# A change to a kernel

A Trainium2 kernel in raw Bass. Each change is traced through the code before it is run; then its result is given, and at the end why.

## The inputs

The reference program's inputs, by name, type and shape:

~~~text
x: float32 [6250, 256]
src: int32 [200000]
dst: int32 [200000]
L0_gnn_W: float32 [3, 256, 256]
L0_gnn_al: float32 [3, 8, 32]
L0_gnn_ar: float32 [3, 8, 32]
L0_gnn_b: float32 [3, 256]
L0_mix_Wq: float32 [256, 256]
L0_mix_Wkv: float32 [512, 256]
L0_mix_Wproj: float32 [256, 256]
L0_mix_bproj: float32 [256]
L0_ffn_gamma: float32 [256]
L0_ffn_beta: float32 [256]
L0_ffn_Wr: float32 [256, 8]
L0_ffn_br: float32 [8]
L0_ffn_W1: float32 [8, 256, 512]
L0_ffn_b1: float32 [8, 512]
L0_ffn_W2: float32 [8, 512, 256]
L0_ffn_b2: float32 [8, 256]
~~~

## The kernel

This version passes the check below. Parts that the changes do not touch are left out, as marked.

~~~python
import numpy as np
import concourse.bass as bass
from concourse import mybir
from contextlib import ExitStack
F32 = mybir.dt.float32
BF16 = mybir.dt.bfloat16
I32 = mybir.dt.int32
U32 = mybir.dt.uint32
U16 = mybir.dt.uint16
ALU = mybir.AluOpType
ACT = mybir.ActivationFunctionType
AX = mybir.AxisListType
P = 128
# ... lines 14 to 16 left out
H = 8
D = C // H
LAYERS = 3
NT = -(-N // P)
NP = NT * P
CH = 4
SLOT = CH * P
RING = 4
LISTS = 2 * RING
BATCH = 4
HALF = 2
# ... lines 28 to 34 stand in the diff
EP = CELLS * CELL * P
NO_NODE = 65535
SLOTS_MAX = EP // SLOT + LISTS
TOTAL_MAX = NT * SLOTS_MAX
ROUNDS = TOTAL_MAX // P + 9
BIG = 4096
EXT = C + 3 * H
MSG = H * (D + 1)
ROW = MSG + 2 * H
UV = 2 * H
PARTS = 3
# ... lines 46 to 79 left out
def build(nc, a, out):
    es = ExitStack()
    with es:
        def sb(name, shape, dt=F32):
            return es.enter_context(nc.sbuf_tensor(name, shape, dt))
# ... lines 85 to 90 left out
        row_lists = nc.dram_tensor("row_lists", (ROUNDS * P * SLOT * 2,), I32).ap()
        dst_lists = nc.dram_tensor("dst_lists", (ROUNDS * P * SLOT,), U16).ap()
# ... lines 93 to 109 left out
        wr = sb("wr", [P, 2, EXPERTS])
        gb = sb("gb", [P, 4])
        br = sb("br", [P, EXPERTS])
        eler = sb("eler", [P, NT, 3 * H])
        uvb = sb("uvb", [P, NT + 1, PARTS, UV], BF16)
        meta = sb("meta", [P, LISTS, CH, 2], I32)
        dstb = sb("dstb", [P, LISTS, SLOT], U16)
        iota_t = sb("iota_t", [P, P])
# ... lines 118 to 124 stand in the diff
        zb = sb("zb", [P, MSG], BF16)
        ctl = sb("ctl", [1, NT, CTL], I32)
        small = sb("small", [P, 256])
        ismall = sb("ismall", [P, 64], I32)
        bst = sb("bst", [P, 3, 6])
        bag = sb("bag", [P, 3, 2])
        deviate = sb("deviate", [P, 1])[:]
        warm = sb("warm", [P, 2])
        xn = sb("xn", [P, 2, C])
# ... lines 134 to 140 stand in the diff
        d16 = msg[:, 0, :, :].rearrange("p c m -> p (c m)")[:, 0:EP // P // 2].bitcast(U16)
        hit = gat[:, :, :, :].rearrange("p a b c -> p (a b c)")
        kept_rows = hit[:, 0:4 * 2 * SLOT].rearrange("p (j w) -> p j w", j=4)
        list_at = ismall[:, 40:44]
        xnTs = region[:, 0:256].rearrange("p (b n) -> p b n", b=2)
        span_flag = ismall[0:1, 8:9]
        second = msg[:, 1, :, :].rearrange("p c m -> p (c m)")
# ... lines 148 to 150 left out
        uv = region[:, 256:256 + NT * UV].rearrange("p (t w) -> p t w", w=UV)
        neg = region[:, 256:768]
        epos = region[:, 768:1280]
        kq = region[:, 1280:1792]
        vx = region[:, 1792:1792 + C + 1]
        ctxk = region[:, 2060:2060 + 2 * BLK].rearrange("p (b n) -> p b n", b=2)
        ats = region[:, 2316 + 8:2572 + 8]
# ... lines 158 to 163 stand in the diff
        wT = region[0:EXPERTS, 1700:1828]
        mi8 = region[:, 1830:1838].bitcast(U32)
        def by_head(x):
# ... lines 167 to 173 stand in the diff
        ex_p = bank[4][:, 0:CH * H].rearrange("p (c h) -> p c h", h=H)
        turned_p = (bank[6], bank[7]), (bank[0], bank[1])
        first_tp, first_hp = (tp, bank[2]), (bank[4], bank[5])
        bias_p = y_psum[1][:, C:2 * C]
        x_in, k_in, w_in, d_in, late_in, experts_in = map(sem, ("x_in", "k_in", "w_in", "d_in", "late_in", "experts_in"))
        ext_ready, var_ready, std_ready, ctl_ready = map(sem, ("ext_ready", "var_ready", "std_ready", "ctl_ready"))
        step_ready, step_summed = sem("step_ready"), sem("step_summed")
# ... lines 181 to 190 left out
        (meta_in, list_ready, gathered, selT_ready, uv_ready, logit_ready, ex_ready,
         slot_done, tile_first, tile_last, half_ready, agg_done, acc_free) = (
            [sem(f"{n}{l}") for l in range(LAYERS)] for n in (
                "meta_in", "list_ready", "gathered",
                "selT_ready", "uv_ready", "logit_ready", "ex_ready", "slot_done", "tile_first", "tile_last",
# ... lines 196 to 202 left out
        selT_first = sem("selT_first")
# ... lines 204 to 216 left out
        AHEAD = LISTS
        block = es.enter_context(nc.Block())
        def tile_slots(eng, T, columns=(3, 9)):
            row = ctl[0:1, bass.ds(T, 1), columns[0]:columns[1]].rearrange("a b c -> a (b c)")
            _, values = nc.values_load_multi_w_load_instructions(row, engines=[eng.engine], min_val=0, max_val=TOTAL_MAX)
            return values
        def tile_loads(eng, T):
            row = ctl[0:1, bass.ds(T, 1), 0:5].rearrange("a b c -> a (b c)")
            _, values = nc.values_load_multi_w_load_instructions(row, engines=[eng.engine], min_val=0, max_val=EP - SLOT)
            return values
        def ring_rounds(eng):
            return eng.value_load(ctl[0:1, 0:1, 10:11].rearrange("a b c -> a (b c)"), min_val=NT // LISTS, max_val=TOTAL_MAX // LISTS)
# ... lines 229 to 233 left out
        def _(sp):
# ... lines 235 to 251 left out
            sp.dma_start(ctl_d, ismall[0:NT, 16:16 + CTL]).then_inc(ctl_out, 16)
            sp.wait_ge(ctl_out, 16)
            sp.dma_start(ctl[:], ctl_d.rearrange("(a t) c -> a t c", a=1)).then_inc(ctl_in, 16)
            def first_store(T, b):
                sp.wait_ge(xT_ready, T + 1)
                sp.dma_start(xnT_d[bass.ds(T, 1), :, :].rearrange("a p c -> (a p) c"),
                             xT[:, b, :, :].rearrange("p a b -> p (a b)")).then_inc(xT_out[b], 16)
                sp.wait_ge(hp_free[0], T + 3)
                sp.dma_start(table[0][bass.ds(T * P, P), :], hrow[:, b, :]).then_inc(row_out[0][b], 16)
# ... lines 261 to 266 left out
            for l in range(LAYERS):
                def edges_of(g, start, first):
                    return nc.s_assert_within(start + (g - first) * SLOT, 0, EP - SLOT,
                                              skip_runtime_bounds_check_because="a tile's slots end inside the padding")
                with sp.If(exact_asked(sp, l) > 0), sp.Fori(0, NT) as T:
                    start, _, last, shift, first = tile_loads(sp, T)
                    with sp.Fori(first, last + 1) as g:
                        sp.wait_ge(seg_free[l], g + shift)
                        sp.sem_inc(turn_taken, 1)
                        sp.dma_start(meta[:, 0, :, :].rearrange("p c w -> p (c w)"),
                                     a["edges"][bass.ds(2 * edges_of(g, start, first), SLOT * 2)].rearrange("(p f) -> p f", p=P)
                                     ).then_inc(seg_meta[l], 16)
                turned_lists = row_lists.rearrange("(r p k f) -> r p k f", p=P, k=P // BATCH, f=BATCH * CH * 2)
                def load_batch(b):
                    half = (b % 2) * BATCH
                    sp.dma_start(meta[:, bass.ds(half, BATCH), :, :].rearrange("p s c w -> p (s c w)"),
                                 turned_lists[bass.ds(b // (P // BATCH), 1), :, bass.ds(b % (P // BATCH), 1), :].rearrange("r p k f -> p (r k f)")
                                 ).then_inc(meta_in[l], 16)
                    sp.dma_start(dstb[:, bass.ds(half, BATCH), :].rearrange("p s e -> p (s e)"),
                                 dst_lists[bass.ds(b * (BATCH * SLOT), BATCH * SLOT)].rearrange("(a e) -> a e", a=1).to_broadcast([P, BATCH * SLOT])
# ... lines 287 to 303 left out
                with sp.Fori(2 if l == 0 else 1, LISTS // BATCH * rounds + 1) as b:
# ... lines 305 to 311 left out
        def _(pool):
# ... lines 313 to 317 left out
            def fetch_lists(i, j):
                at = bass.IndirectOffsetOnAxis(list_at[:, j:j + 1].bitcast(U32), 0)
                pool.wait_ge(at_written, pool.snap(4 * i + (j + 1)))
                pool.sem_inc(turn_taken, 1)
                pool.indirect_dma_start(kept_rows[:, j, :].bitcast(I32), None, a["edges"].rearrange("(s w) -> s w", w=2 * SLOT), at).then_inc(rows_in, 16)
                pool.indirect_dma_start(dstb[:, j, :], None, dst16_d.rearrange("(s w) -> s w", w=SLOT), at).then_inc(rows_in, 16)
            def keep_destinations(i, j):
                pool.dma_start(dst_lists[bass.ds((4 * i + j) * (P * SLOT), P * SLOT)].rearrange("(p w) -> p w", p=P), dstb[:, j, :]).then_inc(rows_kept, 16)
            def keep_rows(i, j):
                pool.wait_ge(rows_whole, pool.snap(4 * i + (j + 3)))
                pool.sem_inc(turn_taken, 1)
                pool.dma_start(row_lists[bass.ds((4 * i + j) * (P * SLOT * 2), P * SLOT * 2)].rearrange("(p w) -> p w", p=P),
# ... lines 330 to 341 left out
            for l in range(LAYERS):
                def gather_row(m, r, c, s_done):
                    pool.indirect_dma_start(gat[:, r, c, :], None, table[l],
                                            bass.IndirectOffsetOnAxis(meta[:, m, c, 0:1].bitcast(U32), 0)
                                            ).then_inc(s_done, 16)
                def announce(r, turn):
                    pool.wait_ge(slot_in[l][r], 16 * CH * turn)
# ... lines 349 to 352 left out
                with pool.If(exact_asked(pool, l) > 0), pool.Fori(0, NT) as T:
                    shift, first, _, _, last, _ = tile_slots(pool, T)
                    with pool.Fori(first, last + 1) as g:
                        pool.wait_ge(seg_meta[l], 16 * (g + shift))
                        pool.sem_inc(turn_taken, 1)
                        for c in range(CH):
# ... lines 359 to 361 left out
                for c in range(CH):
                    gather_row(1, 1, c, slot_in[l][1])
                with pool.Fori(0, rounds) as i:
                    for j in range(LISTS):
                        m, before, r = (j + 2) % LISTS, (j + 1) % RING, (j + 2) % RING
                        if m % BATCH == 0:
                            pool.wait_ge(list_ready[l], LISTS * i + j + 2)
                            pool.sem_inc(turn_taken, 1)
                        pool.wait_ge(slot_done[l], LISTS * i + (j + 2 + AHEAD - RING))
                        pool.sem_inc(turn_taken, 1)
                        for c in range(CH):
                            gather_row(m, r, c, slot_in[l][r])
                            if c + 2 == CH:
# ... lines 375 to 377 left out
        def _(act):
            def row_copy(T, b, l, turn, psum):
# ... lines 380 to 382 left out
                act.activation(hrow[:, b, MSG:ROW], psum[:, C:C + UV], ACT.Copy)
                act.activation(eler[:, bass.ds(T, 1), :].rearrange("p a c -> p (a c)"), psum[:, C:EXT], ACT.Copy).then_inc(hp_free[l], 1)
# ... lines 385 to 389 left out
            def deviations(T, count, turn):
                act.wait_ge(var_ready, turn)
                act.activation(rstd[:, bass.ds(T, count)], rstd[:, bass.ds(T, count)], ACT.Sqrt).then_inc(std_ready, 1)
# ... lines 393 to 413 left out
            def gelu(T, e):
                act.wait_ge(f_h, EXPERTS * T + e + 1)
                for k in range(HB):
                    last = act.activation(gT[:, e % 2, k, :], bank[5 + e % 2][:, k * P:(k + 1) * P], ACT.Gelu,
# ... lines 418 to 430 left out
            def store_tile(T):
                act.wait_ge(f_acc, T + 1)
                act.wait_ge(f_out, 16 * (T + 2))
                act.dma_start(out[bass.ds(T * P, P), :], yacc[:, bass.ds(T % 2, 1), :].rearrange("p a c -> p (a c)")
                              ).then_inc(f_out, 16)
            for l in range(LAYERS):
# ... lines 437 to 451 left out
                def next_rows(T):
                    row_copy(T, 0, l + 1, T + 1, hp)
                    act.drain()
                    act.dma_start(table[l + 1][bass.ds(T * P, P), :], hrow[:, 0, :]).then_inc(row_out[l + 1][0], 16)
                def pairs(T, after):
                    shift, first, end1, end2, last, _ = tile_slots(act, T)
                    n0, n1, n2, n3 = (act.snap(v + shift) for v in (first, end1, end2, last))
# ... lines 459 to 471 left out
                def store_queries(T):
                    act.wait_ge(kq_ready, T + 1)
                    act.dma_start(qT_d[bass.ds(T, 1), :, :].rearrange("a p c -> (a p) c"), kq[:, C:2 * C]).then_inc(q_out, 16)
                def tile(T, previous):
                    def after(part):
# ... lines 477 to 480 left out
                        if part == 3 and l == 0:
                            act.wait_ge(mix_psum, T + 1)
                            act.wait_ge(mix_free, T + 1)
                            act.activation(vx[:, 0:C], bank[5][:, C:2 * C], ACT.Copy)
                            act.activation(neg[:, 0:C], bank[5][:, 0:C], ACT.Relu, scale=-1.0)
# ... lines 486 to 495 left out
                        if part == 3 and l == 1:
                            act.wait_ge(atT_psum, T + 1)
                            act.activation(ats, bank[7][:, 0:C], ACT.Copy).then_inc(ats_ready, 1)
                    pairs(T, after)
                def experts(part, T, following, done, paired):
# ... lines 501 to 503 left out
                    if part == 1:
                        if done is not None:
                            store_tile(done)
# ... lines 507 to 524 left out
                def last_tile(T, expert, following, done):
                    pairs(T, lambda part: experts(part, expert, following, done, True))
                def load_input(T):
                    act.dma_start(xnTs.rearrange("p b n -> p (b n)"),
                                  xnT_d[bass.ds(T, 1), :, :].rearrange("a p c -> (a p) c")).then_inc(xnT_in, 16)
                def load_queries(T):
                    act.dma_start(qTs.rearrange("p b n -> p (b n)"),
                                  qT_d[bass.ds(T, 1), :, :].rearrange("a p c -> (a p) c")).then_inc(qT_in, 16)
# ... lines 533 to 566 left out
        def _(dve):
            dve_v = nc.vector
            def res_tile(T):
                return res[:, bass.ds(T, 1), :].rearrange("p a c -> p (a c)")
# ... lines 571 to 573 left out
            dve_v.tensor_reduce(lo, dcell, AX.X, ALU.min)
            dve_v.tensor_reduce(hi, dcell, AX.X, ALU.max)
            top = small[:, 64:64 + NT]
            dve_v.tensor_scalar(top, base[:, 0:NT], float(P - 1), None, ALU.add)
# ... lines 578 to 585 left out
            dve_v.tensor_tensor(h1, h1, h2, ALU.mult)
            dve.drain()
            fl = small[:, 128:128 + 2 * NT].rearrange("p (w t) -> p w t", w=2)
            for w, at in ((0, K_CELL), (1, K_CINV)):
                dve_v.tensor_tensor(h2, h1, kc[:, at:at + CELLS].unsqueeze(1).to_broadcast(cells), ALU.mult)
                dve.drain()
                dve_v.tensor_reduce(fl[:, w, :], h2, AX.X, ALU.max)
# ... lines 593 to 596 left out
            dve_v.tensor_reduce(lf[0:NT, 0:1], tp[0:NT, 0:P], AX.X, ALU.max)
            dve_v.tensor_reduce(lf[0:NT, 1:2], tp[0:NT, P:2 * P], AX.X, ALU.max)
            dve.drain()
            dve_v.tensor_scalar(lf[0:NT, 0:1], lf[0:NT, 0:1], 1.0, None, ALU.max)
            dve_v.tensor_scalar(lf[0:NT, 1:2], lf[0:NT, 1:2], -1.0, float(BIG), ALU.mult, ALU.add)
# ... lines 602 to 606 left out
            dve_v.tensor_scalar(d16.rearrange("p (s c q) -> p s c q", c=CH, q=P),
                                dcell.rearrange("p a b -> p (a b)").rearrange("p (s q c) -> p s c q", c=CH, q=P),
                                float(NO_NODE), None, ALU.min).then_inc(d16_ready, 1)
            dve_v.tensor_copy(ismall[0:NT, 0:1], lf[0:NT, 1:2])
            dve_v.tensor_copy(ismall[0:NT, 1:2], lf[0:NT, 2:3])
            dve.drain()
            for at in range(2):
                dve_v.tensor_scalar(ismall[0:NT, 2 + at:3 + at], ismall[0:NT, at:at + 1], SHIFT, None, ALU.logical_shift_right)
            dve.drain()
            span = small[:, 236:256]
            low, high, end, held, rows, share, ring, last = (span[0:NT, at:at + 1] for at in range(8))
            dve_v.tensor_copy(span[0:NT, 0:2], ismall[0:NT, 2:4])
            dve.drain()
            dve_v.tensor_tensor(held, high, low, ALU.subtract)
            dve.drain()
            dve_v.tensor_scalar(held, held, 1.0, float(LEAST), ALU.add, ALU.max)
            dve.drain()
            dve_v.tensor_tensor(end, low, held, ALU.add).then_inc(step_ready, 1)
# ... lines 625 to 629 left out
            dve_v.tensor_tensor(rows, held, share, ALU.subtract).then_inc(step_ready, 1)
            dve.wait_ge(step_summed, 3)
            out_ctl = ismall[0:NT, 16:16 + CTL]
            pairs_before, slots_before, slots_all, share_next = (tp[0:NT, at:at + 1] for at in (260, 261, 264, 268))
            dve_v.tensor_tensor(ring, slots_before, share, ALU.subtract)
            dve_v.tensor_scalar(ismall[0:NT, 4:5], slots_all, -1.0, float(LISTS * TOTAL_MAX + 1), ALU.mult, ALU.add)
            dve_v.tensor_scalar(ismall[0:NT, 5:6], slots_all, float(LISTS - 2), None, ALU.add)
            dve.drain()
            dve_v.tensor_scalar(ismall[0:NT, 4:5], ismall[0:NT, 4:5], LISTS - 1, None, ALU.bitwise_and)
            dve_v.tensor_scalar(out_ctl[:, 10:11], ismall[0:NT, 5:6], LISTS.bit_length() - 1, None, ALU.logical_shift_right)
            dve.drain()
            pad = span[0:NT, 8:9]
            dve_v.tensor_copy(pad, ismall[0:NT, 4:5])
            dve.drain()
            dve_v.tensor_tensor(pad, pad, kc[0:NT, K_LAST:K_LAST + 1], ALU.mult)
            dve.drain()
            dve_v.tensor_tensor(held, held, pad, ALU.add)
# ... lines 647 to 655 stand in the diff
            dve_v.tensor_copy(out_ctl[:, 2:3], last)
            dve_v.tensor_copy(out_ctl[:, 7:8], last)
            dve_v.tensor_tensor(out_ctl[:, 3:4], pairs_before, ring, ALU.subtract)
            dve_v.tensor_scalar(out_ctl[:, 4:5], ring, 1.0, None, ALU.add)
            dve_v.scalar_tensor_tensor(out_ctl[:, 8:9], last, 1.0, share_next, ALU.add, ALU.subtract)
            dve.drain()
            third = span[0:NT, 9:11]
            dve_v.tensor_copy(third, ismall[0:NT, 6:8])
# ... lines 664 to 675 left out
            for src, at in ((albc, C), (arbc, C + UV)):
                for l in range(LAYERS):
                    dve_v.tensor_tensor(hv[:, l], wext[:, l, :, 0:C], src[:, l:l + 1, :].to_broadcast([P, 2, C]), ALU.mult)
                dve.drain()
                dve_v.tensor_reduce(wflat[:, :, at:at + H], hr, AX.X, ALU.add)
                dve.drain()
            dve_v.tensor_scalar(wflat[:, :, C + H:C + UV], wflat[:, :, C:C + H], SLOPE, None, ALU.mult).then_inc(ext_ready, 1)
# ... lines 683 to 688 left out
            out_ctl, low = ismall[0:NT, 16:16 + CTL], small[0:NT, 236:237]
# ... lines 690 to 697 left out
            def find_lists(b, j):
                dve_v.tensor_scalar(below, iota[0:NT, :], begins, None, ALU.is_ge)
                dve.drain()
                dve_v.scalar_tensor_tensor(covers, iota[0:NT, :], ends, below, ALU.is_le, ALU.mult).then_inc(mask_ready, 1)
                dve.drain()
                dve_v.tensor_scalar(small[0:NT, 2:4], small[0:NT, 2:4], -float(P), None, ALU.add)
                dve.wait_ge(offset_ready, b + 1)
                dve.sem_inc(turn_taken, 1)
                dve_v.tensor_tensor(small[:, 6:7], tp[:, 273:274], slot_of, ALU.mult)
                dve.drain()
                dve_v.tensor_tensor(small[:, 6:7], small[:, 6:7], tp[:, 272:273], ALU.add)
                dve_v.tensor_scalar(slot_of, slot_of, float(P), None, ALU.add)
# ... lines 710 to 714 left out
            def whole_rows(i, j):
                dve.wait_ge(rows_turned, dve.snap(4 * i + (j + 1)))
                dve.sem_inc(turn_taken, 1)
                for half in range(2):
                    last = dve_v.tensor_copy(kept_rows[:, j, :].bitcast(I32).rearrange("p (s f) -> p f s", f=2 * CH)[:, half * CH:(half + 1) * CH, :],
                                             turned_p[j % 2][half][:].rearrange("p (f s) -> p f s", f=CH))
# ... lines 721 to 731 left out
            def stats(T, count):
# ... lines 733 to 738 left out
                dve_v.tensor_copy(mv[:, bass.ds(T, count), :], bag[:, 0:count, :])
                dve_v.tensor_scalar(rstd[:, bass.ds(T, count)], bag[:, 0:count, 1], EPS, None, ALU.add).then_inc(var_ready, 1)
            def inverse(T, count, turn):
                dve.wait_ge(std_ready, turn)
                dve.sem_inc(turn_taken, 1)
                dve_v.reciprocal(rstd[:, bass.ds(T, count)], rstd[:, bass.ds(T, count)])
                dve.drain()
            def first(T, b):
                dve.wait_ge(xn_free, T + 1)
                dve_v.tensor_scalar(xn[:, b, :], res_tile(T), mv[:, bass.ds(T, 1), 0:1].rearrange("p a b -> p (a b)"),
                                    rstd[:, bass.ds(T, 1)], ALU.subtract, ALU.mult).then_inc(xn_ready, 1)
# ... lines 750 to 752 left out
            first(0, 0)
            with dve.Fori(0, NT // 2 - 1) as i:
                first(2 * i + 1, 1)
                stats(2 * i + 3, 2)
                first(2 * i + 2, 0)
                inverse(2 * i + 3, 2, i + 2)
            first(NT - 2, 1)
            first(NT - 1, 0)
            def normalise(T):
# ... lines 762 to 764 left out
                dve_v.tensor_scalar(xn[:, 1, :], res_tile(T), bag[:, 0, 0:1], deviate, ALU.subtract, ALU.mult).then_inc(f_xn, 1)
# ... lines 766 to 776 left out
            def weights(T):
# ... lines 778 to 780 left out
                dve_v.tensor_scalar(w12[:, 0:1], t, 0.5, 0.5, ALU.mult, ALU.add)
                dve_v.tensor_scalar(w12[:, 1:2], t, -0.5, 0.5, ALU.mult, ALU.add)
                dve.drain()
                dve_v.tensor_scalar(wf, iota[:, 0:EXPERTS], i8[:, 0:1], w12[:, 0:1], ALU.is_equal, ALU.mult)
                dve_v.tensor_scalar(tmp, iota[:, 0:EXPERTS], i8[:, 1:2], w12[:, 1:2], ALU.is_equal, ALU.mult)
# ... lines 786 to 788 left out
            def out_tile(T):
                return yacc[:, bass.ds(T % 2, 1), :].rearrange("p a c -> p (a c)")
            def gather_expert(T, e):
# ... lines 792 to 794 left out
                dve_v.scalar_tensor_tensor(out_tile(T), y_psum[e % 2][:, 0:C], rt[:, R_W + e:R_W + e + 1],
                                           res_tile(T) if e == 0 else out_tile(T), ALU.mult, ALU.add).then_inc(f_yd, 1)
# ... lines 797 to 821 left out
            def exact_maxima(l):
                dve.sem_inc(seg_free[l], 1)
                with dve.If(exact_asked(dve, l) > 0), dve.Fori(0, NT) as T:
                    shift, first, _, _, last, _ = tile_slots(dve, T)
                    dve_v.memset(seg, LOW)
                    with dve.Fori(first, last + 1) as g:
                        dve.wait_ge(seg_rows[l], 16 * CH * (g + shift))
                        dve_v.tensor_scalar(dl[:], meta[:, 0, :, 1:2].rearrange("p c w -> p (c w)"),
                                            base[:, bass.ds(T, 1)], None, ALU.subtract)
                        dve.drain()
                        for c in range(CH):
                            dve_v.tensor_scalar(sel[:, c, :], iota, dl[:, c:c + 1], LOW, ALU.not_equal, ALU.mult)
                        dve.drain()
                        for c in range(CH):
# ... lines 836 to 842 left out
                    for b in range(2):
                        dve_v.tensor_reduce(small[:, 96 + b * H // 2:96 + (b + 1) * H // 2],
                                            bank[6 + b][:, :].rearrange("p (h e) -> p h e", h=H // 2), AX.X, ALU.max)
                    dve.drain()
                    dve_v.tensor_copy(uv[:, bass.ds(T, 1), 0:H].rearrange("p a h -> p (a h)"), small[:, 96:96 + H])
                    dve.drain()
            def reference_logits(l):
                ext = eler[:, :, :].rearrange("p t c -> p c t")
                dve_v.tensor_reduce(small[:, 0:H], ext[:, 0:H, :], AX.X, ALU.max)
                dve_v.tensor_reduce(small[:, H:2 * H], ext[:, 0:H, :], AX.X, ALU.min)
                dve.drain()
                dve_v.tensor_scalar(small[:, H:2 * H], small[:, H:2 * H], -1.0, None, ALU.mult)
# ... lines 855 to 857 left out
                dve_v.tensor_reduce(small[0:2 * H, 16:17], tp[0:2 * H, 0:P], AX.X, ALU.max)
                dve.drain()
                dve_v.tensor_scalar(small[0:2 * H, 32:48], ident[0:2 * H, 0:2 * H], small[0:2 * H, 16:17], None, ALU.mult)
# ... lines 861 to 868 left out
                dve_v.tensor_reduce(small[:, 88:89], small[:, 80:80 + H], AX.X, ALU.max)
# ... lines 870 to 873 left out
                u, v = uv[:, :, 0:H], uv[:, :, H:UV]
# ... lines 875 to 877 left out
                dve_v.tensor_scalar(v, u, SLOPE, None, ALU.mult)
# ... lines 879 to 883 left out
                dve_v.tensor_scalar(v, er, SLOPE, None, ALU.mult)
# ... lines 885 to 888 left out
                rest = hit[:, 1024:1024 + NT * UV].rearrange("p (t c) -> p t c", c=UV)
                part = [uvb[:, 0:NT, i, :] for i in range(PARTS)]
# ... lines 891 to 900 left out
            for l in range(LAYERS):
# ... lines 902 to 907 left out
                dve.sem_inc(selT_ready[l], AHEAD)
                dve.sem_inc(half_ready[l], AHEAD)
                dve.sem_inc(agg_done[l], 3)
                dve.sem_inc(acc_free[l], 1)
                dve.wait_ge(ctl_in, 16)
                if l == 1:
                    dve.sem_inc(o_free, 1)
# ... lines 915 to 934 stand in the diff
                    dve.drain()
# ... lines 936 to 942 stand in the diff
                        msg[:, bass.ds(n % 2, 1), :, :].rearrange("p a c (h d) -> p (a c) h d", h=H),
                        ex_p.unsqueeze(3).to_broadcast([P, CH, H, D + 1]), 1.0,
                        rows_of(g)[:, :, 0:MSG].rearrange("p c (h d) -> p c h d", h=H), ALU.min, ALU.mult)
                def select(g, n, done):
                    for half, ready in enumerate((half_ready[l], done)):
                        at = half * HALF
                        dve.wait_ge(agg_done[l], dve.snap(2 * n + half))
                        dve_v.tensor_tensor(sel[:, at:at + HALF, :], iota_t[:].unsqueeze(1).to_broadcast([P, HALF, P]),
                                            meta[:, bass.ds(g % LISTS, 1), at:at + HALF, 1:2].rearrange("p a c w -> p (a c) w").to_broadcast([P, HALF, P]),
                                            ALU.is_equal).then_inc(ready, 1)
                xo = xn[:, 0, :]
                def divide(T, n_next):
# ... lines 955 to 959 left out
                    dve_v.tensor_tensor(by_head(xo), by_head(acc[:, 0:MSG])[:, :, 0:D],
                                        rec[:].unsqueeze(2).to_broadcast([P, H, D]), ALU.mult).then_inc(acc_free[l], 1)
                def activate(T):
# ... lines 963 to 965 left out
                    if l + 1 < LAYERS:
                        dve_v.scalar_tensor_tensor(xo, xo, LEAK, xo, ALU.mult, ALU.max).then_inc(xo_ready[l], 1)
                    else:
                        dve_v.tensor_tensor(res_tile(T), res_tile(T), xo, ALU.add)
                        dve.drain()
                        dve_v.bn_stats(bst[:, 0, :], res_tile(T))
                        dve.drain()
                        dve_v.bn_aggr(bag[:, 0, :], bst[:, 0, :])
                        dve.drain()
                        dve_v.tensor_scalar(deviate, bag[:, 0, 1:2], 1.0 + EPS, EPS * EPS, ALU.mult, ALU.add).then_inc(f_var, 1)
# ... lines 976 to 982 stand in the diff
                    if previous is not None:
                        divide(previous, n_first)
                    select(first, n_first, tile_first[l])
                    if l + 1 == LAYERS:
                        end1, end2, last, g_next, unshared = tile_slots(dve, T, (5, 10))
                    if previous is not None:
                        if l + 1 < LAYERS:
# ... lines 990 to 992 left out
                        dve.sem_inc(turn_taken, 1)
                        with dve.Fori(unshared, first + 2):
                            dve.sem_inc(slot_done[l], 1)
                    else:
                        dve.drain()
                        dve.sem_inc(slot_done[l], 1)
                    after(0)
# ... lines 1000 to 1011 stand in the diff
                def attend(T):
                    at_p = bank[5][:, 0:2 * BLK].rearrange("p (b n) -> p b n", b=2)
                    dve.wait_ge(at_psum, T + 1)
                    dve_v.tensor_scalar(den, at_p[:, :, P:BLK], 1e-6, None, ALU.max)
                    dve.drain()
                    dve_v.reciprocal(den, den)
                    dve.drain()
                    dve_v.tensor_tensor(att.rearrange("p (b h d) -> p b h d", b=2, d=D), at_p[:, :, 0:P].rearrange("p b (h d) -> p b h d", d=D),
                                        den.unsqueeze(3).to_broadcast([P, 2, P // D, D]), ALU.mult).then_inc(at_ready, 1)
                def attended(T):
                    dve.wait_ge(o_psum, T + 1)
                    dve_v.tensor_tensor(res_tile(T), res_tile(T), bank[6][:, 0:C], ALU.add).then_inc(o_free, 1)
                def tile(T, previous):
                    def after(part):
                        if l == 0 and part == 4:
# ... lines 1027 to 1029 left out
                            dve_v.tensor_copy(vx[:, C:C + 1], valid[:, bass.ds(T, 1)])
                            dve_v.scalar_tensor_tensor(kq[:, 0:C], bank[5][:, 0:C], 0.0, epos[:, 0:C], ALU.max, ALU.add)
# ... lines 1032 to 1046 left out
                else:
                    dve.wait_ge(experts_in, 16 * LATE)
                    dve.sem_inc(f_yd, 2)
                    def last_tile(T, expert, following, done):
                        def after(part):
                            if part == 0 and done is not None:
                                finish_tile(done)
# ... lines 1054 to 1072 left out
                if l == 0:
                    dve.wait_ge(ctx_done, 1)
                    mask = kc[:, K_MASK:K_MASK + P]
                    for b in range(2):
                        dve_v.tensor_tensor(ctxk[:, b, 0:P], bank[6 + b][:, b * P:(b + 1) * P], mask, ALU.mult)
                        dve_v.tensor_scalar(ctxk[:, b, P:BLK], mask.rearrange("p (h d) -> p h d", d=D)[:, :, 0], bank[6 + b][:, C:C + 1], None, ALU.mult)
# ... lines 1079 to 1081 left out
        def _(pe):
# ... lines 1083 to 1090 left out
            held = small[0:NT, 239:242]
            pe.matmul(tp[0:NT, 260:263], kc[0:NT, K_TRI:K_TRI + NT], held, start=True, stop=True)
            pe.matmul(tp[0:NT, 263:266], ones[0:NT, 0:NT], held, start=True, stop=True)
            pe.matmul(tp[0:NT, 266:269], kc[0:NT, K_NEXT:K_NEXT + NT], held, start=True, stop=True).then_inc(step_summed, 1)
# ... lines 1095 to 1099 left out
            with pe.Fori(0, (ring_rounds(pe) + 65) // 64) as i:
# ... lines 1101 to 1103 left out
                for j in range(4):
                    pe.wait_ge(rows_real, pe.snap(4 * i + (j + 1)))
                    pe.wait_ge(rows_whole, pe.snap(4 * i + (j + 1)))
                    for f in range(2 * CH):
                        last = pe.transpose(turned_p[j % 2][f // CH][:, (f % CH) * P:(f % CH + 1) * P],
                                            kept_rows[:, j, :].rearrange("p (q f) -> p f q", f=2 * CH)[:, f, :], ident)
# ... lines 1110 to 1120 left out
            def first(T, b):
# ... lines 1122 to 1127 left out
            with pe.Fori(0, NT // 2) as i:
                first(2 * i, 0)
                first(2 * i + 1, 1)
# ... lines 1131 to 1145 left out
            def up(e):
                for k in range(HB):
                    for c in range(2):
                        last = pe.matmul(bank[5 + e % 2][:, k * P:(k + 1) * P], w1[:, e, c, k * P:(k + 1) * P],
# ... lines 1150 to 1179 left out
                    down(T, 6)
                    down(T, 7)
                if part == 3 and following is not None:
                    if T is not None:
                        pe.wait_ge(f_wT, T + 1)
                    turn_next(following)
            for l in range(LAYERS):
                pe.wait_ge(extremes, l + 1)
# ... lines 1188 to 1206 stand in the diff
                        last = pe.transpose(bank[6 + h // 4][:, (h % 4) * P:(h % 4 + 1) * P], seg[:, h, :], ident)
                    last.then_inc(seg_turned[l], 1)
                pe.wait_ge(uvb_ready, l + 1)
                if l == 0:
                    pe.wait_ge(late_in, 16 * LATE)
# ... lines 1212 to 1219 stand in the diff
                        for c in range(half * HALF, half * HALF + HALF):
                            last = pe.matmul(acc[:, 0:MSG], sel[:, c, :], msg[:, bass.ds(m % 2, 1), c, :].rearrange("p a m -> p (a m)"),
                                             start=opens and c == 0, stop=closes and c + 1 == CH)
                        last.then_inc(agg_done[l], 1)
                def pairs(T, after, opening=None):
                    shift, first = tile_slots(pe, T, (3, 5))
                    m0 = pe.snap(first + AHEAD)
                    n0 = pe.snap(m0 + shift)
                    if opening is not None:
                        begin_experts(opening)
                    prepare_next(n0, T)
                    m1, m2, m3 = (pe.snap(v + AHEAD) for v in tile_slots(pe, T, (5, 8)))
                    pe.wait_ge(acc_free[l], T + 1)
                    aggregate(n0, tile_first[l], T + 1, opens=True)
                    after(0)
# ... lines 1235 to 1241 stand in the diff
                    prepare_next(n3, T + 1)
                    aggregate(n3, tile_last[l], T + 1, closes=True)
                    after(4)
                def turn_last(T):
                    pe.wait_ge(xo_ready[l], T + 1)
                    pe.wait_ge(hp_free[l + 1], T + 1)
                    turn_tile(xn[:, 0, :], xoT_psum[l])
                def add_context(T):
                    pe.wait_ge(kq_ready, T + 1)
                    for b in range(2):
                        last = pe.matmul(bank[6 + b][:, 0:C + 1], kq[:, b * P:(b + 1) * P], vx, start=False, stop=False)
# ... lines 1253 to 1256 left out
                def tile(T, previous):
                    def after(part):
# ... lines 1259 to 1262 left out
                        if part == 2 and l == 0:
                            for c in range(2):
                                last = pe.matmul(bank[5][:, :], xnTs[:, c, :], wkvT[:, c, :], start=(c == 0), stop=(c == 1))
                            last.then_inc(mix_psum, 1)
                        if part == 1:
# ... lines 1268 to 1275 left out
                            else:
                                pe.wait_ge(ctx_ready, 1)
                                pe.wait_ge(qT_in, 16 * (T + 1))
                                for b in range(2):
                                    last = pe.matmul(bank[5][:, b * BLK:(b + 1) * BLK], qTs[:, b, :], ctxk[:, b, :], start=True, stop=True)
                                last.then_inc(at_psum, 1)
                        if part == 3 and l == 1:
                            pe.wait_ge(at_ready, T + 1)
                            turn_tile(att, atT_psum, bank[7])
                        if part == 4 and l == 1:
                            pe.wait_ge(ats_ready, T + 1)
                            pe.wait_ge(o_free, T + 1)
                            for b in range(2):
                                last = pe.matmul(bank[6][:, 0:C], ats[:, b * P:(b + 1) * P], wpT[:, b, :], start=(b == 0), stop=(b == 1))
# ... lines 1290 to 1314 left out
                if l == 0:
                    zeros(bank[6][:, 0:C + 1], False, True)
                    zeros(bank[7][:, 0:C + 1], False, True).then_inc(ctx_done, 1)
# ... lines 1318 to 1345 left out
~~~

## The check

Each version is built for the chip and then run in the instruction-level simulator with its race detector on. The run must end, and the outputs must be finite and agree with the reference within bounds. A version can fail by a data race, a semaphore race, a deadlock, NaN or inf, wrong values, a read of memory that it has not written, or a refusal by the build. The simulator fills memory that was never written with NaN and refuses most reads of bytes that still belong to an earlier tile.

## Change 1, to the kernel above

~~~diff
--- before.py
+++ after.py
@@ -28,7 +28,6 @@
 LEAST = 5
 CTL = 11
 BLK = P + P // D
-THIRD = 21846
 CELL = 64
 SHIFT = (SLOT // CELL).bit_length() - 1
 CELLS = 32
@@ -118,7 +117,6 @@
         gat = sb("gat", [P, RING, CH, ROW])
         dl = sb("dl", [P, CH])
         sel = sb("sel", [P, CH, P])
-        selT = sb("selT", [P, SLOT], BF16)
         lg2 = sb("lg2", [P, CH, UV])
         lg = sb("lg", [P, CH, H])
         msg = sb("msg", [P, 2, CH, MSG])
@@ -134,7 +132,7 @@
         xT = sb("xT", [P, 2, 2, P])
         hrow = sb("hrow", [P, 2, ROW])
         rec = sb("rec", [P, H])
-        region = sb("region", [P, 3584])
+        region = sb("region", [P, 3616])
         dcell = region[:, 0:CELLS * CELL].bitcast(I32).rearrange("p (a b) -> p a b", b=CELL)
         albc = region[:, 2048:2048 + LAYERS * C].rearrange("p (l c) -> p l c", c=C)
         arbc = region[:, 2816:2816 + LAYERS * C].rearrange("p (l c) -> p l c", c=C)
@@ -158,6 +156,7 @@
         qTs = region[:, 2580:2836].rearrange("p (b n) -> p b n", b=2)
         den = region[:, 2836:2844].rearrange("p (b h) -> p b h", b=2)
         att = region[:, 2844:3100]
+        selT = region[:, 3104:3104 + SLOT].bitcast(BF16).rearrange("p (b e) -> p b e", b=2)
         gT = region[:, 0:1024].rearrange("p (s b n) -> p s b n", s=2, b=HB)
         yacc = region[:, 1024:1536].rearrange("p (s c) -> p s c", s=2)
         rt = region[:, 1536:1600]
@@ -167,7 +166,7 @@
             return x.rearrange("p (h d) -> p h d", h=H)
         bank = [es.enter_context(nc.psum_tensor(f"bank{i}", [P, 512], F32)) for i in range(8)]
         acc = bank[0]
-        uv_p = bank[2]
+        uv_p = bank[2][:, 0:2 * CH * PARTS * UV].rearrange("p (b w) -> p b w", b=2)
         y_psum = (bank[1], bank[7])
         q_psum = bank[1][:, 0:C]
         tp = hp = bank[3]
@@ -647,9 +646,9 @@
             dve.drain()
             dve_v.tensor_tensor(last, ring, held, ALU.add)
             for j in range(2):
-                dve_v.tensor_scalar(ismall[0:NT, 6 + j:7 + j], held, float(j - 2), float(THIRD), ALU.add, ALU.mult)
-            dve.drain()
-            dve_v.tensor_scalar(ismall[0:NT, 6:8], ismall[0:NT, 6:8], 16, None, ALU.logical_shift_right)
+                dve_v.tensor_scalar(ismall[0:NT, 6 + j:7 + j], held, float(j - 3), None, ALU.add)
+            dve.drain()
+            dve_v.tensor_scalar(ismall[0:NT, 6:8], ismall[0:NT, 6:8], 1, None, ALU.logical_shift_right)
             dve_v.tensor_scalar(out_ctl[:, 0:1], low, float(SLOT), None, ALU.mult)
             dve_v.scalar_tensor_tensor(out_ctl[:, 1:2], ring, 1.0, share, ALU.add, ALU.add)
             dve_v.scalar_tensor_tensor(out_ctl[:, 9:10], ring, 1.0, share, ALU.add, ALU.add)
@@ -915,20 +914,21 @@
                 if l == 0:
                     dve.wait_ge(late_in, 16 * LATE)
                     dve_v.tensor_tensor(b_bc[:, 2, :], b_bc[:, 2, :], bproj[:], ALU.add)
-                def selectT(g, T, done):
+                def selectT(g, n, T, done):
                     dve.wait_ge(list_ready[l], g)
-                    dve_v.tensor_scalar(selT[:], dstb[:, bass.ds(g % LISTS, 1), :].rearrange("p a e -> p (a e)"),
+                    dve_v.tensor_scalar(selT[:, n % 2, :] if isinstance(n, int) else selT[:, bass.ds(n % 2, 1), :].rearrange("p b e -> p (b e)"), dstb[:, bass.ds(g % LISTS, 1), :].rearrange("p a e -> p (a e)"),
                                         node[:, bass.ds(T, 1)], None, ALU.is_equal).then_inc(done, 1)
-                selectT(1, 0, selT_first)
+                selectT(1, 1, 0, selT_first)
+                selectT(2, 0, 0, selT_first)
                 def rows_of(g):
                     return gat[:, bass.ds(g % RING, 1), :, :].rearrange("p a c w -> p (a c) w")
                 def logits(T, g, n, g_next, T_next, opening=False):
                     dve.wait_ge(uv_ready[l], n)
                     if l + 1 < LAYERS:
-                        uv_e = uv_p[:, 0:CH * UV].rearrange("p (c w) -> p c w", w=UV)
+                        uv_e = uv_p[:, bass.ds(n % 2, 1), 0:CH * UV].rearrange("p b (c w) -> p (b c) w", w=UV)
                     else:
                         uv_e = lg2[:]
-                        dve_v.tensor_reduce(uv_e, uv_p[:, 0:CH * PARTS * UV].rearrange("p (c k w) -> p c w k", k=PARTS, w=UV), AX.X, ALU.add)
+                        dve_v.tensor_reduce(uv_e, uv_p[:, bass.ds(n % 2, 1), :].rearrange("p b (c k w) -> p (b c) w k", k=PARTS, w=UV), AX.X, ALU.add)
                         dve.drain()
                     dve.wait_ge(gathered[l], g)
                     dve_v.tensor_tensor(lg2[:], rows_of(g)[:, :, MSG:ROW], uv_e, ALU.add)
@@ -936,7 +936,7 @@
                     if opening:
                         dve_v.tensor_scalar(iota_t[:], iota, base[:, bass.ds(T, 1)], None, ALU.add)
                     dve_v.tensor_tensor(lg[:], lg2[:, :, 0:H], lg2[:, :, H:UV], ALU.max).then_inc(logit_ready[l], 1)
-                    selectT(g_next, T_next, selT_ready[l])
+                    selectT(g_next, n, T_next, selT_ready[l])
                 def messages(g, n):
                     dve.wait_ge(ex_ready[l], n)
                     dve_v.scalar_tensor_tensor(
@@ -976,7 +976,7 @@
                 def pairs(T, previous, after):
                     shift, first = tile_slots(dve, T, (3, 5))
                     n_first = dve.snap(first + shift)
-                    logits(T, first, n_first, first + 1, T, True)
+                    logits(T, first, n_first, first + 2, T, True)
                     messages(first, n_first)
                     if l + 1 < LAYERS:
                         end1, end2, last, g_next, unshared = tile_slots(dve, T, (5, 10))
@@ -1000,12 +1000,15 @@
                     for part, (begin, end) in enumerate(((first + 1, end1), (end1, end2), (end2, last))):
                         with dve.Fori(begin, end) as g:
                             n = dve.snap(g + shift)
-                            logits(T, g, n, g + 1, T)
+                            if part < 2:
+                                logits(T, g, n, g + 2, T)
+                            else:
+                                logits(T, g, n, g_next, T + 1)
                             messages(g, n)
                             select(g, n, slot_done[l])
                         after(1 + part)
                     n_last = dve.snap(last + shift)
-                    logits(T, last, n_last, g_next, T + 1)
+                    logits(T, last, n_last, g_next + 1, T + 1)
                     messages(last, n_last)
                     select(last, n_last, tile_last[l])
                     after(4)
@@ -1188,19 +1191,24 @@
                 pe.matmul(tp[0:2 * H, 0:P], small[:, 0:2 * H], ident, start=True, stop=True).then_inc(extremesT, 1)
                 pe.wait_ge(spread, l + 1)
                 pe.matmul(tp[:, 0:2 * H], ones[0:2 * H, :], small[0:2 * H, 32:48], start=True, stop=True).then_inc(spread_done, 1)
-                def prepare(T):
+                def prepare(n, T):
+                    if isinstance(n, int):
+                        from_selT, to_uv = selT[:, n % 2, :], uv_p[:, n % 2, :]
+                    else:
+                        from_selT = selT[:, bass.ds(n % 2, 1), :].rearrange("p b e -> p (b e)")
+                        to_uv = uv_p[:, bass.ds(n % 2, 1), :].rearrange("p b w -> p (b w)")
                     for c in range(CH):
                         if l + 1 < LAYERS:
                             for k in range(PARTS):
-                                last = pe.matmul(uv_p[:, c * UV:(c + 1) * UV], selT[:, c * P:(c + 1) * P],
+                                last = pe.matmul(to_uv[:, c * UV:(c + 1) * UV], from_selT[:, c * P:(c + 1) * P],
                                                  uvb[:, bass.ds(T, 1), k, :].rearrange("p a w -> p (a w)"), start=(k == 0), stop=(k + 1 == PARTS))
                         else:
-                            last = pe.matmul(uv_p[:, c * PARTS * UV:(c + 1) * PARTS * UV], selT[:, c * P:(c + 1) * P],
+                            last = pe.matmul(to_uv[:, c * PARTS * UV:(c + 1) * PARTS * UV], from_selT[:, c * P:(c + 1) * P],
                                              uvb[:, bass.ds(T, 1), :, :].rearrange("p a k w -> p (a k w)"), start=True, stop=True)
                     last.then_inc(uv_ready[l], 1)
                 def prepare_next(m, T):
                     pe.wait_ge(selT_ready[l], m)
-                    prepare(T)
+                    prepare(m, T)
                 with pe.If(exact_asked(pe, l) > 0), pe.Fori(0, NT) as T:
                     pe.wait_ge(seg_max[l], T + 1)
                     for h in range(H):
@@ -1212,8 +1220,9 @@
                     pe.sem_inc(mix_free, 1)
                     for b in range(2):
                         zeros(bank[6 + b][:, 0:C + 1], True, False)
-                pe.wait_ge(selT_first, l + 1)
-                prepare(0)
+                for n in (1, 2):
+                    pe.wait_ge(selT_first, 2 * l + n)
+                    prepare(n, 0)
                 def aggregate(m, whole, count, opens=False, closes=False):
                     for half, (ready, at_least) in enumerate(((half_ready[l], m), (whole, count))):
                         pe.wait_ge(ready, at_least)
@@ -1235,7 +1244,7 @@
                     for part, (begin, end) in enumerate(((m0 + 1, m1), (m1, m2), (m2, m3))):
                         with pe.Fori(begin, end) as m:
                             n = pe.snap(m + shift)
-                            prepare_next(n, T)
+                            prepare_next(n, T if part < 2 else T + 1)
                             aggregate(n, slot_done[l], m)
                         after(1 + part)
                     n3 = pe.snap(m3 + shift)
~~~

### Trace

**1. The hunks in order.**
- `THIRD` goes, and so does the standalone `selT`. `region` grows from 3584 to 3616 columns.
- The new `selT` is `region[:, 3104:3616]` viewed as BF16 [P, 2, 512].
- `uv_p` becomes two halves of `bank[2]`, each CH*PARTS*UV = 4*3*16 = 192 fp32.
- The split values in `ismall` 6:8 change from thirds to halves.
- `selectT` gains `n`, picks half `n % 2`, and is issued twice before the loops. `logits` reads half `n % 2` and selects two pairs ahead. Part 2 and the last pair use `g_next` and `g_next + 1` with T + 1.
- On PE, `prepare` gains `n`. Two prepares precede the loop, waiting `selT_first` at 2l+1 and 2l+2. Part 2 prepares for T + 1.

**2. Space and views.** SBUF falls: `selT` took 1024 bytes per partition and `region` grows by 128. The BF16 view holds 512 fp32 columns = 1024 bf16 = 2 x 512. In `bank[2]`, 2 x 192 x 4 = 1536 bytes, inside the 2048 of one bank. The matmul output is fp32 in PSUM and the moving and stationary operands are BF16 in SBUF, so the operands are legal.

**3. Does `selT` share bytes with something live?** `att` ends at 3100 and `qTs` at 2836. `arbc` covers 2816 to 3584 and does overlap. Its printed reader is the DVE `tensor_tensor` into `hv`, followed by `dve.drain()`, before the layer loop. Lines 148 to 150 are left out, so any tenant there, `seg` possibly, cannot be placed. If `seg` did overlap, the previous layer's last PE read of `selT` would matter. That read is the prepare before `aggregate(n3, ..., closes=True)`, and the final divide has to follow that aggregate. No fault shows here.

**4. Do the new split values match the loops?** A tile has `held` slots, `first = ring + 1` and `last = ring + held`. The middle holds held - 2. The new parts are (held-3)>>1 and (held-2)>>1, which sum to held - 3 for either parity, leaving exactly one slot for part 2. With held = 5 (`LEAST`) they are 1, 1, 1; with held = 8 they are 2, 3, 1. Part 2 is therefore g = last - 1 only. The sums forming the ends lie in left-out lines; the old thirds, (h-2)/3 and (h-1)/3, fit the same use. A drain stands between the two writes of `ismall` 6:8.

**5. Which slot goes with which number?** Before the loop, n = 1 uses half 1 with slot 1, and n = 2 uses half 0 with slot 2. `logits(first)` at n = 1 selects slot 3 into half 1. Parts 0 and 1 end at g = last - 2, which selects `last`. Part 2 selects `g_next`, the next tile's first slot. The last pair selects `g_next + 1`, its second slot. PE mirrors that: T up to part 1, T + 1 in part 2 and at n3. Its `n` carries AHEAD = 8, an even number, so the parity agrees. The values are right, a shared slot included.

**6. Does `list_ready` reach the further slot?** The pad makes the total 8R + 1. The final `g_next` is 8R + 2, and the new wait asks for 8R + 3. The loader runs batches through b = 2R, whose slots are 8R to 8R + 3. The increments are left out, but a batch covers four slots and the wait stays within the last one. In the middle, slot 4b waited for at g = 4b - 2 needs slots through 4b - 5 released, and those were selected earlier. No cycle appears.

**7. Semaphore counts.** `selT_first` gets two increments per layer from DVE alone, and the PE waits are 1, 2, then 3, 4, then 5, 6. `uv_ready[l]` is 2 after the opening, then gains one per `prepare_next`. `selT_ready[l]` starts at 8 and is 8 + n after `logits(n)`. PE at m = 8 + n prepares pair n + 2. That overwrites uv half n % 2, whose DVE read preceded the increment. `selT` half n % 2 is rewritten by DVE only after `wait_ge(uv_ready[l], n)`. Bytes of the same half are ordered.

**8. What of the other half of `bank[2]`?** Previously `prepare(n+1)` needed `selectT` after the read of pair n, and the next read needed `uv_ready` n + 1. Write and read of the bank alternated. Now, on the first trip, PE issues prepare(1) into columns 192:384 and then prepare(2) into 0:192. DVE passes `wait_ge(uv_ready[l], 1)` after the first alone. It then reads `uv_p[:, bass.ds(n % 2, 1), 0:CH * UV]`, columns 192:256 of `bank[2]`. PE's only gate for prepare(2) is `pe.wait_ge(selT_first, 2 * l + n)`, met by a DVE instruction issued earlier. Nothing orders prepare(2) against the read in logits(1).

**9. Does a later wait close it in the steady state?** logits(1) raises `selT_ready` to 9. PE then runs prepare of pair 3 into half 1. DVE goes on through messages(1), which waits on ACT's `ex_ready`, and select(1), which waits `agg_done` 2 and 3 against an initial 3. logits(2) waits `uv_ready` 2, already there, and `gathered`. It reads half 0. In a middle trip, select(n) waits for `agg_done` 2n + 1, that is aggregate(n-1), which follows prepare of pair n + 1 on PE. It does not follow prepare of pair n + 2, while logits(n+1) reads `bank[2]`. The pairing stays open on every trip. In the last layer the `tensor_reduce` over 192 columns makes the read longer.

**10. Does disjointness of columns help?** Both operands span all 128 partitions, hence all four quadrants. The Trainium skill's page on PSUM states that a TensorE write and a VectorE read in one bank and quadrant at once raise `PSUM_COLLISION`, disjoint columns included, and tells authors to guard by bank, not by address. The half split is by address only.

**11. Accumulation bits.** `start=True` clears the bits of the whole bank, the other half included. The three `k` matmuls of a column group run back to back, and the other half is already complete, with data kept. The sums are not harmed.

**12. Weighing.** The slot arithmetic, parity, semaphore counts and lookahead hold on the printed lines. The one fault is the unordered PE write and DVE read of `bank[2]`, first possible at prepare(2) against logits(1) in layer 0 and recurring afterwards. The forecast is a PSUM bank conflict reported as a data race. The remaining doubt is whether the check judges PSUM by bank or by bytes; by bytes alone the version would be expected to pass.

Verdict before the run: it fails with a data race (chance of passing: 36 in 100).

### Result

The version failed with a data race.

~~~text
PsumBankConflict: PSUM bank conflict (core 0): DVE READ(bank2) and the earlier PE WRITE(bank2) both use PSUM bank 2, partitions 0-31, and nothing orders them: the earlier instruction is PE instruction #266 and engine DVE is only synchronized with PE instructions through #254.
Prior Instruction I-9031 :  PE Matmult out=[dt.float32@bank2_set+48:[[512, 128], [1, 16]]] in=[dt.bfloat16@uvb_set+32:[[2400, 128], [1, 16]], dt.bfloat16@region_set+6592:[[7232, 128], [1, 128]]] start_tensor_calc=False stop_tensor_calc=True tile_size=(128, 128) tile_position=(0, 0)  update:S[uv_ready0]++1
Current Instruction I-3634 : DVE TensorTensor out=[dt.float32@lg2_set:[[64, 128], [1, 64]]] in=[dt.float32@gat_set:R[DVE_tmp_3643][[4480, 128], [280, 4], [1, 16]], dt.float32@bank2_set:R[DVE_tmp_3651][[512, 128], [1, 64]]] op=AluOpType.add 
~~~

## Why change 1 failed

Another version passed the same check. Against the failing version (the hunks that bear on the fault; 6 others are left out):

~~~diff
--- before.py
+++ after.py
@@ -166,7 +166,7 @@
             return x.rearrange("p (h d) -> p h d", h=H)
         bank = [es.enter_context(nc.psum_tensor(f"bank{i}", [P, 512], F32)) for i in range(8)]
         acc = bank[0]
-        uv_p = bank[2][:, 0:2 * CH * PARTS * UV].rearrange("p (b w) -> p b w", b=2)
+        uv_p = bank[2]
         y_psum = (bank[1], bank[7])
         q_psum = bank[1][:, 0:C]
         tp = hp = bank[3]
@@ -914,21 +914,20 @@
                 if l == 0:
                     dve.wait_ge(late_in, 16 * LATE)
                     dve_v.tensor_tensor(b_bc[:, 2, :], b_bc[:, 2, :], bproj[:], ALU.add)
-                def selectT(g, n, T, done):
+                def selectT(g, T, done):
                     dve.wait_ge(list_ready[l], g)
-                    dve_v.tensor_scalar(selT[:, n % 2, :] if isinstance(n, int) else selT[:, bass.ds(n % 2, 1), :].rearrange("p b e -> p (b e)"), dstb[:, bass.ds(g % LISTS, 1), :].rearrange("p a e -> p (a e)"),
+                    dve_v.tensor_scalar(selT[:], dstb[:, bass.ds(g % LISTS, 1), :].rearrange("p a e -> p (a e)"),
                                         node[:, bass.ds(T, 1)], None, ALU.is_equal).then_inc(done, 1)
-                selectT(1, 1, 0, selT_first)
-                selectT(2, 0, 0, selT_first)
+                selectT(1, 0, selT_first)
                 def rows_of(g):
                     return gat[:, bass.ds(g % RING, 1), :, :].rearrange("p a c w -> p (a c) w")
                 def logits(T, g, n, g_next, T_next, opening=False):
                     dve.wait_ge(uv_ready[l], n)
                     if l + 1 < LAYERS:
-                        uv_e = uv_p[:, bass.ds(n % 2, 1), 0:CH * UV].rearrange("p b (c w) -> p (b c) w", w=UV)
+                        uv_e = uv_p[:, 0:CH * UV].rearrange("p (c w) -> p c w", w=UV)
                     else:
                         uv_e = lg2[:]
-                        dve_v.tensor_reduce(uv_e, uv_p[:, bass.ds(n % 2, 1), :].rearrange("p b (c k w) -> p (b c) w k", k=PARTS, w=UV), AX.X, ALU.add)
+                        dve_v.tensor_reduce(uv_e, uv_p[:, 0:CH * PARTS * UV].rearrange("p (c k w) -> p c w k", k=PARTS, w=UV), AX.X, ALU.add)
                         dve.drain()
                     dve.wait_ge(gathered[l], g)
                     dve_v.tensor_tensor(lg2[:], rows_of(g)[:, :, MSG:ROW], uv_e, ALU.add)
@@ -936,7 +935,7 @@
                     if opening:
                         dve_v.tensor_scalar(iota_t[:], iota, base[:, bass.ds(T, 1)], None, ALU.add)
                     dve_v.tensor_tensor(lg[:], lg2[:, :, 0:H], lg2[:, :, H:UV], ALU.max).then_inc(logit_ready[l], 1)
-                    selectT(g_next, n, T_next, selT_ready[l])
+                    selectT(g_next, T_next, selT_ready[l])
                 def messages(g, n):
                     dve.wait_ge(ex_ready[l], n)
                     dve_v.scalar_tensor_tensor(
@@ -1191,24 +1187,19 @@
                 pe.matmul(tp[0:2 * H, 0:P], small[:, 0:2 * H], ident, start=True, stop=True).then_inc(extremesT, 1)
                 pe.wait_ge(spread, l + 1)
                 pe.matmul(tp[:, 0:2 * H], ones[0:2 * H, :], small[0:2 * H, 32:48], start=True, stop=True).then_inc(spread_done, 1)
-                def prepare(n, T):
-                    if isinstance(n, int):
-                        from_selT, to_uv = selT[:, n % 2, :], uv_p[:, n % 2, :]
-                    else:
-                        from_selT = selT[:, bass.ds(n % 2, 1), :].rearrange("p b e -> p (b e)")
-                        to_uv = uv_p[:, bass.ds(n % 2, 1), :].rearrange("p b w -> p (b w)")
+                def prepare(T):
                     for c in range(CH):
                         if l + 1 < LAYERS:
                             for k in range(PARTS):
-                                last = pe.matmul(to_uv[:, c * UV:(c + 1) * UV], from_selT[:, c * P:(c + 1) * P],
+                                last = pe.matmul(uv_p[:, c * UV:(c + 1) * UV], selT[:, c * P:(c + 1) * P],
                                                  uvb[:, bass.ds(T, 1), k, :].rearrange("p a w -> p (a w)"), start=(k == 0), stop=(k + 1 == PARTS))
                         else:
-                            last = pe.matmul(to_uv[:, c * PARTS * UV:(c + 1) * PARTS * UV], from_selT[:, c * P:(c + 1) * P],
+                            last = pe.matmul(uv_p[:, c * PARTS * UV:(c + 1) * PARTS * UV], selT[:, c * P:(c + 1) * P],
                                              uvb[:, bass.ds(T, 1), :, :].rearrange("p a k w -> p (a k w)"), start=True, stop=True)
                     last.then_inc(uv_ready[l], 1)
                 def prepare_next(m, T):
                     pe.wait_ge(selT_ready[l], m)
-                    prepare(m, T)
+                    prepare(T)
                 with pe.If(exact_asked(pe, l) > 0), pe.Fori(0, NT) as T:
                     pe.wait_ge(seg_max[l], T + 1)
                     for h in range(H):
@@ -1220,9 +1211,8 @@
                     pe.sem_inc(mix_free, 1)
                     for b in range(2):
                         zeros(bank[6 + b][:, 0:C + 1], True, False)
-                for n in (1, 2):
-                    pe.wait_ge(selT_first, 2 * l + n)
-                    prepare(n, 0)
+                pe.wait_ge(selT_first, l + 1)
+                prepare(0)
                 def aggregate(m, whole, count, opens=False, closes=False):
                     for half, (ready, at_least) in enumerate(((half_ready[l], m), (whole, count))):
                         pe.wait_ge(ready, at_least)
~~~

`uv_p = bank[2][:, 0:2 * CH * PARTS * UV]` puts both halves in one PSUM bank. PE runs `prepare(1, 0)` and then `prepare(2, 0)`, with only a wait on `selT_first` between them, which DVE has raised twice before it starts `logits`. DVE passes `dve.wait_ge(uv_ready[l], 1)` after the first prepare and reads half 1, columns 192:256.

The prior instruction writes `bank2_set+48`, 16 columns: half 0, c = 3, with `uvb_set+32` as k = 2. Its `region_set+6592` is 2 * 3104 + 384, again half 0, c = 3. So it is the last matmul of `prepare(2, 0)`. A prepare has 4 * 3 = 12 matmuls, and 266 - 12 = 254, the point up to which DVE is synchronized. The reader is therefore very likely `logits` at n = 1.

The deciding rule comes from the message (bank 2, partitions 0-31, "nothing orders them") and from the Trainium skill's PSUM page: guard by bank × quadrant, not by address.

The repair returns to one `uv_p`, one opening `prepare(0)` and one-pair lookahead. `prepare_next` again waits on a `selectT` placed behind the read, and the next read waits on its `uv_ready`. That cures the conflict. The PSUM page measures a TensorE write against a VectorE read at disjoint columns raising `PSUM_COLLISION`, so a chip can be harmed when they overlap in time.

The trace in hindsight. The forecast was right. Step 8 decided it: it named `prepare(2)` against the read in `logits(1)`, the pair that the offsets and 266 - 12 = 254 point to. Step 10 supplied the bank rule. Step 12's doubt, whether the check judges PSUM by bank or by bytes, is settled: by bank and partition group, since columns 48:64 and 192:256 do not meet. Step 3 (other tenants of `region`), step 4 (how the ends are summed) and step 6 (batch loading and release) rested partly on left-out lines. The run stopped before the later pairs, so those points are only partly run in this version. Step 9's steady-state overlap follows from the code but is not run.

To carry over. When a PSUM buffer is doubled so that PE may write one half while another engine reads the other, check that the halves lie in different banks or quadrants, or that a semaphore orders write and read. Disjoint columns of one bank do not suffice.
